# A change to a kernel

A Trainium2 kernel in raw Bass. Each change is traced through the code before it is run; then its result is given, and at the end why.

## The inputs

From the reference program:

~~~python
kernel_name = 'mk_gnn_ffn_d1_gnn_r32_4f9da9'
~~~

The reference program's inputs, by name, type and shape:

~~~text
x: float32 [3125, 256]
src: int32 [53125]
dst: int32 [53125]
L0_gnn_W_self: float32 [256, 256]
L0_gnn_W_neigh: float32 [256, 256]
L0_gnn_b: float32 [256]
L0_ffn_gate_w: float32 [256, 16]
L0_ffn_gate_b: float32 [16]
L0_ffn_w1: float32 [16, 256, 512]
L0_ffn_b1: float32 [16, 512]
L0_ffn_w2: float32 [16, 512, 256]
L0_ffn_b2: float32 [16, 256]
L0_ffn_gamma: float32 [256]
L0_ffn_beta: float32 [256]
~~~

## The kernel

This version passes the check below. Parts that the changes do not touch are left out, as marked.

~~~python
import concourse.bass as bass
from concourse import mybir
from contextlib import ExitStack
N = 3125
D = 256
E = 53125
NEXP = 16
F = 512
EPS = 1e-5
P = 128
KC = D // P
FC = F // P
BT = 125
NB = N // BT
GB = 5
NG = NB // GB
GT = GB * BT
ET = -(-E // P)
TPR = 8
ER = ET // TPR
ETP = ET + 8
QT = 4
QR = 4
RING = QT * QR
NIT = ET // RING
LAG = 2
AGGW = N + P + 9
FAR = 1.0e6
NWIN = -(-N // P)
WSS = 16.0
WS1 = 16.0
WS2 = 64.0
NITEM = NEXP + (2 * N - NEXP) // P
SKIP = 1 << 20
ARENA = 7680
NTHR = -(-N // P)
def build(nc, x, src, dst, w_self, w_neigh, gnn_b, gate_w, gate_b, w1, b1, w2, b2, gamma, beta, out):
    f32, f16, i32, u32 = mybir.dt.float32, mybir.dt.float16, mybir.dt.int32, mybir.dt.uint32
    ALU = mybir.AluOpType
    ACT = mybir.ActivationFunctionType
    AX = mybir.AxisListType
    ctx = ExitStack()
    with ctx:
        def sb(name, shape, dt=f32):
            return ctx.enter_context(nc.sbuf_tensor(name, shape, dt))
        def sem(name):
            return ctx.enter_context(nc.semaphore(name))
        def dram(name, shape, dt=f32):
            return nc.dram_tensor(name, shape, dt, kind="Internal").ap()
        h_tab = dram("h_tab", [N, 2 * D], f16)
        xh_tab = dram("xh_tab", [N, 2 * D], f16)
        xx_tab = dram("xx_tab", [N, 2 * D])
        z_tab = dram("z_tab", [2 * N, D])
        W1 = sb("W1", [P, NEXP, 2, KC, F], f16)
        W2 = sb("W2", [P, NEXP, 2, FC, D], f16)
        AGG = sb("AGG", [P, KC + 1, AGGW])
        ident = sb("ident", [P, P])
        ident16 = sb("ident16", [P, P], f16)
        iota = sb("iota", [P, P])
        iotap = sb("iotap", [P, 1])
        iota16 = sb("iota16", [P, P], f16)
        ones16 = sb("ones16", [P, P], f16)
        bias_one = sb("bias_one", [1, BT])
        lower = sb("lower", [BT, BT])
        lower16 = sb("lower16", [BT, BT], f16)
        ws = sb("ws", [P, 2, KC, D], f16)
        wn = sb("wn", [P, KC, D])
        gw = sb("gw", [P, KC, NEXP])
# ... lines 69 to 84 left out
        def part(words):
            a = at[0]
            at[0] += words
            assert at[0] <= ARENA, at[0]
            return arena[:, a:a + words]
        pro = W2[:, :, :, :, :].rearrange("p e s c f -> p (e s c f)").bitcast(f32)
        X = pro[0:BT, 0:NB * D].rearrange("p (b d) -> p b d", d=D)
        H = pro[0:BT, NB * D:2 * NB * D].rearrange("p (b d) -> p b d", d=D)
        pr1 = W1[:, :, :, :, :].rearrange("p e s c f -> p (e s c f)").bitcast(f32)
        H16 = pr1[0:BT, 0:NB * D].bitcast(f16).rearrange("p (b a d) -> p b a d", a=2, d=D)
        o = NB * D
        L = TPR * P
# ... lines 97 to 117 left out
        assert o + 420 + KC * D <= NEXP * 2 * KC * F // 2
        msg = part(RING * D).bitcast(f16).rearrange("p (q u a d) -> p q u a d", u=QT, a=2, d=D)
        oh = part(2 * QT * P // 2).bitcast(f16).rearrange("p (h u c) -> p h u c", u=QT, c=P)
        wstg1 = W1[:, NEXP - 1, :, :, :].rearrange("p s c f -> p (s c f)").bitcast(f32)
        wstg2 = W2[:, NEXP - 1, :, :, :].rearrange("p s c f -> p (s c f)").bitcast(f32)
# ... lines 123 to 125 left out
        stage = part(RING).bitcast(i32).rearrange("p (h u) -> p h u", u=QT)
        hx_h = part(D).bitcast(f16).rearrange("p (a d) -> p a d", d=D)
        hx_x = part(D)
        hT = part(2 * KC * BT // 2).bitcast(f16).rearrange("p (a k t) -> p a k t", a=2, k=KC)
        deg = part(BT)
        meanT = part(KC * BT).rearrange("p (k t) -> p k t", t=BT)
        xx = part(2 * D).rearrange("p (a d) -> p a d", d=D)
        xh = part(D).bitcast(f16).rearrange("p (a d) -> p a d", d=D)
        xtT = part(KC * BT).rearrange("p (k t) -> p k t", t=BT)
        stats = part(6)[0:BT, :]
# ... lines 136 to 138 left out
        BK = NB * 2
        CH = BK // NG
# ... lines 141 to 143 left out
        agg_f = AGG[:, :, :].rearrange("p k c -> p (k c)")
        gT = agg_f[0:NEXP, 0:N].rearrange("p (b t) -> p b t", t=BT)
        AFTER_GT = N + 1
        ag = [AFTER_GT]
        def spare(words):
            a = ag[0]
            ag[0] += words
            assert ag[0] <= (KC + 1) * AGGW, ag[0]
            return agg_f[:, a:a + words]
        wt = spare(NB * 2)[0:BT, :].rearrange("p (b k) -> p b k", k=2)
        dl = spare(NB)[0:BT, :]
        e1 = spare(NB)[0:BT, :]
        oh2 = spare(NB * 2 * NEXP)[0:BT, :].rearrange("p (b k e) -> p b k e", k=2, e=NEXP)
        prod = spare(NB * 2 * NEXP)[0:BT, :].rearrange("p (b k e) -> p b k e", k=2, e=NEXP)
        gates = spare(NB * NEXP)[0:BT, :].rearrange("p (b e) -> p b e", e=NEXP)
        ohs, incl, excl, keep = [spare(NEXP * NB // 2)[0:BT, :].bitcast(f16) for _ in range(4)]
        posb_w = spare(NEXP * NB)
        posb = posb_w[0:BT, :]
        tokf = spare(NB * 2)[0:BT, :].rearrange("p (b k) -> p b k", k=2)
        slotf = spare(BK)[0:BT, :]
        rowf, itemf, wts = [spare(BK)[0:BT, :] for _ in range(3)]
        sloti = spare(BK)[0:BT, :].bitcast(i32)
        pv = [spare(CH * 2 * NITEM)[0:BT, :].rearrange("p (j a i) -> p j a i", a=2, i=NITEM) for _ in range(2)]
        eq = [z.rearrange("p b k e -> p (b k e)")[:, 0:CH * NITEM].rearrange("p (j i) -> p j i", i=NITEM) for z in (prod, oh2)]
        skip = posb_w[:, 0:NITEM]
        thr = spare(NTHR)
        cmp1 = posb_w[:, 0:NEXP * NTHR].rearrange("p (e k) -> p e k", k=NTHR)
        cnt, ntile, pincl, cmp2, scr = [spare(NEXP) for _ in range(5)]
        at[0] = 0
        xsr = part(4 * D).rearrange("p (s w) -> p s w", w=D)
        idx = part(4).bitcast(i32)
        xT = part(2 * 2 * KC * P // 2).bitcast(f16).rearrange("p (s a k t) -> p s a k t", s=2, a=2, k=KC)
        meta = part(4 * 2).rearrange("p (s w) -> p s w", w=2)
        b1e = part(2 * FC).rearrange("p (s c) -> p s c", c=FC)
        hr = part(2 * F).rearrange("p (s t) -> p s t", t=F)
        hh = part(2 * F // 2).bitcast(f16).rearrange("p (s t) -> p s t", t=F)
        hl = part(2 * F // 2).bitcast(f16).rearrange("p (s t) -> p s t", t=F)
        yo = part(4 * D).rearrange("p (s d) -> p s d", d=D)
        WPLACE = 2 * KC * F + 4 * FC * D
        agg_w = agg_f[:, AFTER_GT:AFTER_GT + WPLACE].bitcast(f16)
        w1e = agg_w[:, 0:4 * KC * F].rearrange("p (s a k f) -> p s a k f", s=2, a=2, k=KC)
        w2e = agg_w[:, 4 * KC * F:2 * WPLACE].rearrange("p (s a c d) -> p s a c d", s=4, a=2, c=FC)
# ... lines 186 to 195 left out
        Z = [z.rearrange("p (b k d) -> p b k d", k=2, d=D) for z in late[0:NG]]
        late = late[NG:]
        Y = [late[c // 2][:, c % 2 * GB * D:(c % 2 + 1) * GB * D].rearrange("p (b d) -> p b d", d=D) for c in range(NG)]
# ... lines 199 to 207 left out
        PS = ctx.enter_context(nc.psum_tensor("PS", [P, 8, 512], f32))
        p_agg = [PS[:, b * (KC + 1):(b + 1) * (KC + 1), 0:P] for b in range(2)]
        p_hT = PS[:, 6, 0:KC * P].bitcast(f16).rearrange("p (a k t) -> p a k t", a=2, k=KC)
        p_xT = PS[:, 6, KC * P:2 * KC * P].rearrange("p (k t) -> p k t", t=P)
        p_x1 = PS[0:BT, 7, 0:D]
        p_lg = PS[0:BT, 7, D:D + NEXP]
        p_pos = PS[0:BT, 0, 0:NEXP * NB]
        p_gT = PS[0:NEXP, 1:8, :].rearrange("p n (h t) -> p (n h) t", t=P)
        p_cnt = PS[:, 1, 0:NEXP]
        p_item = PS[0:1, 7, 2 * P:2 * P + NITEM]
        p_meta = PS[:, 0, 0:2 * NITEM].rearrange("p (a i) -> p a i", a=2)
        p_x16 = [PS[:, s, 0:256].bitcast(f16).rearrange("p (a k t) -> p a k t", a=2, k=KC) for s in range(2)]
        p_h = [PS[:, 2 + s, :] for s in range(2)]
        p_y = [PS[:, 4 + s, 0:D] for s in range(2)]
# ... lines 222 to 276 left out
        tok_made = sem("tok_made")
        slots_made = sem("slots_made")
        oh_row_made = sem("oh_row_made")
        pv_made = sem("pv_made")
        eq_made = sem("eq_made")
        gate_step = sem("gate_step")
        chunk_done = sem("chunk_done")
        tok_of_made = sem("tok_of_made")
        meta_of_made = sem("meta_of_made")
        idx_made = sem("idx_made")
        gates_made = sem("gates_made")
        gT_made = sem("gT_made")
        gT_copied = sem("gT_copied")
        tail_loaded = sem("tail_loaded")
        delta = sem("delta")
# ... lines 292 to 297 left out
        items_ready = sem("items_ready")
        xs_in = [sem(f"xs_in{s}") for s in range(4)]
        x16_made = sem("x16_made")
        x16_copied = sem("x16_copied")
        meta_taken = sem("meta_taken")
# ... lines 303 to 320 left out
        POOL_LOW = 3
        BANKED = [slice(b, min(b + 2, GB)) for b in range(0, GB, 2)]
        HT = TPR // 2
        x_b = x.rearrange("(c b p) d -> c p b d", p=BT, b=GB)
        h_b = h_tab.rearrange("(c b p) d -> c p b d", p=BT, b=GB)
        DMA = 16
        def carry(engine):
            engine.sem_inc(waits_passed, 1)
        def counted_link(engine, signal, base):
            n = [0]
            def link(ins, alone=False):
                n[0] += 1
                ins.then_inc(signal, 1)
                engine.wait_ge(signal, base + n[0])
                if alone:
                    carry(engine)
            return link, n
        def rsqrt(v, link, var, tmp, y):
            link(v.tensor_scalar(tmp[0], var, EPS, None, ALU.add))
            link(v.tensor_scalar(tmp[1].bitcast(i32), tmp[0].bitcast(i32), 1, None, ALU.logical_shift_right))
            link(v.tensor_scalar(y.bitcast(i32), tmp[1].bitcast(i32), -1.0, float(0x5F3759DF), ALU.mult, ALU.add))
            for _ in range(3):
                link(v.scalar_tensor_tensor(tmp[1], y, -0.5, y, ALU.mult, ALU.mult))
                link(v.tensor_tensor(tmp[1], tmp[1], tmp[0], ALU.mult))
                link(v.scalar_tensor_tensor(y, tmp[1], 1.5, y, ALU.add, ALU.mult))
        def run_item(job, n, ahead, m):
            k = n + ahead
            if m is not None:
                job(k % 4, m + k // 4)
            elif 0 <= k < NITEM:
                job(k % 4, k // 4)
        block = ctx.enter_context(nc.Block())
        SPANS = [(0, LAG, "both", None), (LAG, LAG + 1, "both", "first"), (LAG + 1, NEXP - 1, "both", "block"),
                 (NEXP - 1, NEXP, "last w1", "block"), (NEXP, NIT - 1, None, "block"), (NIT - 1, NIT, None, "last")]
        LATE = [(0, 1, None, False, False), (1, LAG + 1, "both", False, False), (LAG + 1, LAG + 2, "both", True, False),
                (LAG + 2, NEXP, "both", True, True), (NEXP, NEXP + 1, "last w1", True, True), (NEXP + 1, NIT, None, True, True)]
        @block.sync
        def _(sp):
# ... lines 359 to 366 left out
            for t, a in ((wsf, w_self.rearrange("(k p) d -> p k d", p=P)),
                         (wnf, w_neigh.rearrange("(k p) d -> p k d", p=P)),
                         (gw[:, :, :], gate_w.rearrange("(k p) e -> p k e", p=P)),
                         (brow[:, :], gnn_b.rearrange("(a d) -> a d", a=1)),
                         (gb_b[:, :], gate_b.rearrange("(a d) -> a d", a=1).to_broadcast([BT, NEXP])),
                         (beta_b[:, :], beta.rearrange("(a d) -> a d", a=1).to_broadcast([BT, D])),
                         (b1rows, b1.rearrange("e (c f) -> (e c) f", f=P))):
                sp.dma_start(t, a).then_inc(const_loaded, DMA)
# ... lines 375 to 388 left out
            def block_load(j):
                sp.wait_ge(hT_made, j + 1)
                sp.dma_start(hx_h[0:BT, :, :], h_tab[bass.ds(j * BT, BT), :].rearrange("p (a d) -> p a d", a=2)).then_inc(hxh_loaded, DMA)
                sp.wait_ge(x1_made, j + 1)
                sp.dma_start(hx_x[0:BT, :], x[bass.ds(j * BT, BT), :]).then_inc(hxx_loaded, DMA)
            def block_store(j):
                sp.wait_ge(x1_ready, j + 1)
                sp.dma_start(xx_tab[bass.ds(j * BT, BT), :].rearrange("p (a d) -> p a d", a=2), xx[0:BT, :, :]).then_inc(xx_stored, DMA)
                sp.wait_ge(xt_lo, j + 1)
                carry(sp)
                sp.dma_start(xh_tab[bass.ds(j * BT, BT), :].rearrange("p (a d) -> p a d", a=2), xh[0:BT, :, :]).then_inc(xh_stored, DMA)
# ... lines 400 to 413 left out
                        block_load(i - LAG)
                    if own in ("block", "last"):
                        block_store(i - LAG - 1)
            block_load(NB - 1)
            block_store(NB - 2)
            block_store(NB - 1)
            sp.wait_ge(logits_out, NB)
            sp.wait_ge(xx_stored, (NB + 1) * DMA)
            sp.wait_ge(xh_stored, (NB + 1) * DMA)
            sp.dma_start(wstg3.rearrange("p (c d) -> p c d", d=D),
                         w2[NEXP - 1, :, :].rearrange("(c p) d -> p c d", p=P)).then_inc(w2_loaded, DMA)
            def xx_load(q):
                sp.dma_start(XX3[q][0:BT, :, :, :],
                             xx_tab[q * GT:(q + 1) * GT, :].rearrange("(b p) (a d) -> p b a d", p=BT, a=2)).then_inc(zx_loaded[q], DMA)
            sp.wait_ge(w2_lo, NEXP + 1)
            sp.wait_ge(gT_copied, 1)
            xx_load(0)
            sp.dma_start(b2s, b2).then_inc(tail_loaded, DMA)
            sp.dma_start(gamma_b, gamma.rearrange("(a d) -> a d", a=1).to_broadcast([BT, D])).then_inc(tail_loaded, DMA)
            sp.wait_ge(w2_copied, NITEM)
            xx_load(1)
            for s in range(4):
                sp.wait_ge(yo_out[s], NITEM // 4 * DMA)
            for q in range(NG):
                if q >= 2:
                    xx_load(q)
                sp.dma_start(Z[q][0:BT, :, :, :],
                             z_tab[2 * q * GT:2 * (q + 1) * GT, :].rearrange("(b p k) d -> p b k d", p=BT, k=2)).then_inc(zx_loaded[q], DMA)
            for q in range(NG):
                sp.wait_ge(out_ready, q + 1)
                sp.dma_start(out_b[q], Y[q][0:BT, :, :]).then_inc(out_stored, DMA)
            sp.wait_ge(out_stored, NG * DMA)
        @block.gpsimd
        def _(pool):
# ... lines 448 to 450 left out
            g.iota(need[0:1, 1:ER + 1], [[BT, NIT], [0, 2]], base=-BT * (LAG - 1), channel_multiplier=0,
                   allow_small_or_imprecise_dtypes=True).then_inc(consts_made, 1)
            g.memset(ident[:, :], 0.0).then_inc(consts_made, 1)
            g.memset(lower[:, :], 0.0).then_inc(consts_made, 1)
            g.memset(bias_one[:, :], WSS).then_inc(consts_made, 1)
# ... lines 456 to 458 left out
            pool.wait_ge(consts_made, 8)
            g.affine_select(out=ident[:, :], in_=ident[:, :], compare_op=ALU.not_equal, fill=1.0,
                            base=0, pattern=[[-1, P]], channel_multiplier=1).then_inc(consts_made, 1)
            g.affine_select(out=lower[:, :], in_=lower[:, :], compare_op=ALU.is_ge, fill=1.0,
                            base=0, pattern=[[-1, BT]], channel_multiplier=1).then_inc(consts_made, 1)
            g.tensor_copy(iota16[:, :], iota[:, :]).then_inc(consts_made, 1)
            pool.wait_ge(consts_made, 11)
            g.tensor_copy(ident16[:, :], ident[:, :]).then_inc(consts_made, 1)
            g.tensor_copy(lower16[:, :], lower[:, :]).then_inc(consts_made, 1)
            pool.wait_ge(edges_loaded, 6 * DMA)
# ... lines 469 to 481 left out
                        carry(pool)
                        for j in range(TPR):
                            g.indirect_dma_start(msg[:, j // QT, j % QT, :, :].rearrange("p a d -> p (a d)"), None, h_tab[:, :],
                                                 bass.IndirectOffsetOnAxis(ap=stage[:, j // QT, j % QT:j % QT + 1], axis=0)
                                                 ).then_inc(fb_gathered[j], DMA)
            with pool.Fori(0, NIT) as i:
                for s in range(QR):
                    pool.wait_ge(stage_ready, QR * i + s + 1)
                    carry(pool)
                    for u in range(QT):
                        g.indirect_dma_start(msg[:, s, u, :, :].rearrange("p a d -> p (a d)"), None, h_tab[:, :],
                                             bass.IndirectOffsetOnAxis(ap=stage[:, s, u:u + 1], axis=0)
                                             ).then_inc(gathered[s], DMA)
            pool.wait_ge(mean_made, NB)
            g.iota(tokf, [[2 * BT, NB], [1, 2]], base=1, channel_multiplier=2, allow_small_or_imprecise_dtypes=True).then_inc(tok_made, 1)
            pool.wait_ge(slots_made, 1)
            g.tensor_tensor(oh2, oh2, wt.unsqueeze(3).to_broadcast([BT, NB, 2, NEXP]), ALU.mult).then_inc(gate_step, 1)
            pool.wait_ge(gate_step, 1)
            g.tensor_tensor(gates, oh2[:, :, 0, :], oh2[:, :, 1, :], ALU.add).then_inc(gates_made, 1)
            pool.wait_ge(tok_made, 1)
            tok1 = tokf.rearrange("p b k -> p (b k)")
            for c in range(NG):
                js = slice(c * CH, (c + 1) * CH)
                pool.wait_ge(eq_made, c + 1)
                if c >= 2:
                    pool.wait_ge(chunk_done, c - 1)
                g.tensor_tensor(pv[c % 2][:, :, 0, :], eq[c % 2], tok1[:, js].unsqueeze(2).to_broadcast([BT, CH, NITEM]), ALU.mult).then_inc(pv_made, 1)
                g.tensor_tensor(pv[c % 2][:, :, 1, :], eq[c % 2], wts[:, js].unsqueeze(2).to_broadcast([BT, CH, NITEM]), ALU.mult).then_inc(pv_made, 1)
            def fetch(s, m):
                n = 4 * m + s
                pool.wait_ge(x16_copied, n + 1)
                carry(pool)
                g.tensor_copy(idx[:, s:s + 1], tok_of[:, bass.ds(n, 1)]).then_inc(idx_made, 1)
                pool.wait_ge(idx_made, n + 1)
                carry(pool)
                g.indirect_dma_start(xsr[:, s, :].bitcast(f16), None, xh_tab[:, :],
                                     bass.IndirectOffsetOnAxis(ap=idx[:, s:s + 1], axis=0)).then_inc(xs_in[s], DMA)
            def take(s, m):
                if not (isinstance(m, int) and m == 0):
                    pool.wait_ge(yo_out[s], DMA * m)
                carry(pool)
                g.tensor_copy(meta[:, s, :], meta_of[:, bass.ds(4 * m + s, 1), :].rearrange("p n w -> p (n w)")).then_inc(meta_taken, 1)
            def send(s, m):
                pool.wait_ge(yo_ready, 4 * m + s + 3)
                carry(pool)
                g.indirect_dma_start(z_tab[:, :], bass.IndirectOffsetOnAxis(ap=meta[:, s, 0:1].bitcast(i32), axis=0),
                                     yo[:, s, :], None, bounds_check=2 * N - 1, oob_is_err=False).then_inc(yo_out[s], DMA)
            def pool_step(n, m=None):
                for job, ahead in ((fetch, 6), (send, 0), (take, 2)):
                    run_item(job, n, ahead, m)
            pool.wait_ge(tok_of_made, 1)
            pool.wait_ge(meta_of_made, 2)
            for n in range(-6, 4):
                pool_step(n)
            with pool.Fori(1, NITEM // 4 - 2) as m:
                for s in range(4):
                    pool_step(s, m)
            for n in range(NITEM - 8, NITEM):
                pool_step(n)
            def add_x1(q):
                pool.wait_ge(scaled, q + 1)
                g.tensor_tensor(Y[q][0:BT, :, :], Y[q][0:BT, :, :], XX3[q][0:BT, :, 0, :], ALU.add).then_inc(out_ready, 1)
            def add_z(q):
                pool.wait_ge(zx_loaded[q], 2 * DMA)
                for bs in BANKED:
                    g.tensor_tensor(Z[q][0:BT, bs, 0, :], Z[q][0:BT, bs, 0, :], Z[q][0:BT, bs, 1, :], ALU.add).then_inc(z_added, 1)
            for q in range(NG - 1):
                add_z(q)
            add_x1(0)
# ... lines 551 to 554 left out
        def _(act):
# ... lines 556 to 576 left out
            def stage_quad(i, s):
                act.wait_ge(quads_done, QR * i + s + 1)
                a.activation(stage[:, s, :], srcT[:, bass.ds(RING * i + QT * s, QT)], ACT.Copy).then_inc(stage_ready, 1)
            def hT_out(j):
                act.wait_ge(hT_made, j + 2)
                a.activation(hT, p_hT[:, :, :, 0:BT], ACT.Copy).then_inc(hT_copied, 1)
            def xt_high(j):
                act.wait_ge(xt_made, j + 1)
                act.wait_ge(xh_stored, DMA * (j + 1))
                a.activation(xh[0:BT, 0, :], xx[0:BT, 1, :], ACT.Copy).then_inc(xt_hi, 1)
            def xtT_out(j):
                act.wait_ge(xtT_made, j + 1)
                a.activation(xtT, p_xT[:, :, 0:BT], ACT.Copy).then_inc(xtT_copied, 1)
# ... lines 590 to 623 left out
            a.activation(W2[:, NEXP - 1, 0, :, :].rearrange("p c d -> p (c d)"), wstg3, ACT.Copy, scale=WS2).then_inc(w2_hi, 1)
            act.wait_ge(gT_made, 1)
            a.activation(gT, p_gT[:, 0:NB, 0:BT], ACT.Copy).then_inc(gT_copied, 1)
            def x_out(s, m):
                n = 4 * m + s
                act.wait_ge(x16_made, n + 1)
                act.wait_ge(l1_done, n + 1)
                a.activation(xT[:, s % 2, :, :, :], p_x16[s % 2], ACT.Copy).then_inc(x16_copied, 1)
            def relu(s, m):
                n = 4 * m + s
                act.wait_ge(l1_done, n + 3)
                act.wait_ge(w1_copied, n + 1)
                act.wait_ge(h_split, n + 1)
                for c in range(FC):
                    ins = a.activation(hr[:, s % 2, c * P:(c + 1) * P], p_h[s % 2][:, c * P:(c + 1) * P], ACT.Relu,
                                       bias=b1e[:, s % 2, c:c + 1], scale=1.0 / WS1)
                ins.then_inc(relu_done, 1)
            def high(s, m):
                n = 4 * m + s
                act.wait_ge(relu_done, n + 3)
                act.wait_ge(l2_done, n + 1)
                a.activation(hh[:, s % 2, :], hr[:, s % 2, :], ACT.Copy).then_inc(hi_split, 1)
            def weigh(s, m):
                n = 4 * m + s
                act.wait_ge(l2_done, n + 3)
                act.wait_ge(meta_taken, n + 1)
                if not (isinstance(m, int) and m == 0):
                    act.wait_ge(yo_out[s], DMA * m)
                a.activation(yo[:, s, :], p_y[s % 2], ACT.Copy, scale=meta[:, s, 1:2]).then_inc(yo_ready, 1)
            act.wait_ge(items_ready, 1)
            act.sem_inc(relu_done, 2)
            act.sem_inc(yo_ready, 2)
            act.sem_inc(x16_copied, 4)
            def act_step(n, m=None):
                for job, ahead in ((x_out, 3), (relu, 2), (high, 2), (weigh, 0)):
                    run_item(job, n, ahead, m)
# ... lines 660 to 673 left out
        def _(pe):
# ... lines 675 to 677 left out
            for j in range(TPR):
                t.transpose(PS[:, j, 0:ER], srowf[:, j * P:(j + 1) * P], ident[0:ER, 0:ER])
                t.transpose(PS[:, j, P:P + ER], drowf[:, j * P:(j + 1) * P], ident[0:ER, 0:ER])
            t.transpose(PS[0:1, 0, 2 * P:2 * P + ER], bmin, ident[0:ER, 0:ER])
            t.transpose(PS[0:1, 1, 2 * P:2 * P + ER], bad, ident[0:ER, 0:ER])
            pe.wait_ge(const_loaded, 7 * DMA)
            ins = t.transpose(PS[:, 2, 2 * P:2 * P + NEXP * FC], b1rows, ident[0:NEXP * FC, 0:NEXP * FC])
            ins.then_inc(edge_T, 1)
            pe.wait_ge(edge_out, 6)
            pe.sem_inc(quads_done, QR)
            def tile_sums(bank, s, u, h, first, last):
                p = p_agg[bank]
                for k in range(KC):
                    for a in range(2):
                        t.matmul(p[:, k, :], msg[:, s, u, a, k * P:(k + 1) * P], oh[:, h, u, :],
                                 start=(first and a == 0), stop=(last and a == 1))
                return t.matmul(p[:, KC, :], ones16[:, :], oh[:, h, u, :], start=first, stop=last)
# ... lines 695 to 705 left out
            def turn_h(j):
                pe.wait_ge(hxh_loaded, DMA * (j + 1))
                for a in range(2):
                    for k in range(KC):
                        ins = t.transpose(p_hT[:, a, k, 0:BT], hx_h[0:BT, a, k * P:(k + 1) * P], ident16[0:BT, 0:BT])
                ins.then_inc(hT_made, 1)
            def x1_sum(j):
                pe.wait_ge(hT_copied, j + 1)
                pe.wait_ge(x1_made, j + 1)
                t.matmul(p_x1, bias_one[:, :], brow[:, :], start=True, stop=False)
                for ha, wa in ((0, 0), (1, 0), (0, 1)):
                    for k in range(KC):
                        t.matmul(p_x1, hT[:, ha, k, :], ws[:, wa, k, :], start=False, stop=False)
                pe.wait_ge(mean_made, j + 1)
                for k in range(KC):
                    ins = t.matmul(p_x1, meanT[:, k, :], wn[:, k, :], start=False, stop=(k == KC - 1))
                ins.then_inc(x1_summed, 1)
            def turn_xt(j):
                pe.wait_ge(xt_made, j + 1)
                for k in range(KC):
                    ins = t.transpose(p_xT[:, k, 0:BT], xx[0:BT, 1, k * P:(k + 1) * P], ident[0:BT, 0:BT])
                ins.then_inc(xtT_made, 1)
            def gate(j):
                pe.wait_ge(xtT_copied, j + 1)
                for k in range(KC):
                    ins = t.matmul(p_lg, xtT[:, k, :], gw[:, k, :], start=(k == 0), stop=(k == KC - 1))
                ins.then_inc(logits, 1)
# ... lines 733 to 754 left out
            turn_xt(NB - 1)
            gate(NB - 1)
            pe.wait_ge(ohs_made, 1)
            t.matmul(p_cnt, ones16[0:BT, :], incl.rearrange("p (e b) -> p e b", b=NB)[:, :, NB - 1], start=True, stop=True).then_inc(counted, 1)
            t.matmul(p_pos, lower16[:, :], ohs, start=True, stop=False)
            t.matmul(p_pos, ones16[0:BT, 0:BT], excl, start=False, stop=True).then_inc(pos_made, 1)
            pe.wait_ge(item_cols, 1)
            t.transpose(p_item, scr[0:NITEM, 0:1], ident[0:NITEM, 0:NITEM]).then_inc(item_T, 1)
            for c in range(NG):
                pe.wait_ge(oh_row_made, c + 1)
                pe.wait_ge(pv_made, 2 * (c + 1))
                for j in range(CH):
                    ins = t.matmul(p_meta, oh_row[:, c * CH + j, :], pv[c % 2][:, j, :, :],
                                   start=(c == 0 and j == 0), stop=(c == NG - 1 and j == CH - 1))
                ins.then_inc(chunk_done, 1)
            pe.wait_ge(gates_made, 1)
            pe.wait_ge(items_ready, 1)
            for b in range(NB):
                ins = t.transpose(p_gT[:, b, 0:BT], gates[:, b, :], ident[0:BT, 0:BT])
            ins.then_inc(gT_made, 1)
            def turn(s, m):
                n = 4 * m + s
                pe.wait_ge(xs_in[s], DMA * (m + 1))
                pe.wait_ge(x16_copied, n + 3)
                v = xsr[:, s, :].bitcast(f16).rearrange("p (a k h) -> p a k h", a=2, k=KC)
                for h in range(2):
                    for k in range(KC):
                        ins = t.transpose(p_x16[s % 2][:, h, k, :], v[:, h, k, :], ident16[:, :])
                ins.then_inc(x16_made, 1)
            def up(s, m):
                n = 4 * m + s
                pe.wait_ge(w1_copied, n + 1)
                pe.wait_ge(x16_copied, n + 5)
                pe.wait_ge(relu_done, n + 1)
                for c in range(FC):
                    terms = [(wa, xa, k) for wa, xa in ((0, 0), (0, 1), (1, 0)) for k in range(KC)]
                    for y, (wa, xa, k) in enumerate(terms):
                        ins = t.matmul(p_h[s % 2][:, c * P:(c + 1) * P], w1e[:, s % 2, wa, k, c * P:(c + 1) * P],
                                       xT[:, s % 2, xa, k, :], start=(y == 0), stop=(y == len(terms) - 1))
                ins.then_inc(l1_done, 1)
            def down(s, m):
                n = 4 * m + s
                pe.wait_ge(w2_copied, n + 1)
                pe.wait_ge(h_split, n + 3)
                pe.wait_ge(yo_ready, n + 1)
                terms = [(h, wa, c) for h, wa in ((hh, 0), (hh, 1), (hl, 0)) for c in range(FC)]
                for y, (h, wa, c) in enumerate(terms):
                    ins = t.matmul(p_y[s % 2], h[:, s % 2, c * P:(c + 1) * P], w2e[:, s, wa, c, :],
                                   start=(y == 0), stop=(y == len(terms) - 1))
                ins.then_inc(l2_done, 1)
            pe.wait_ge(items_ready, 1)
            pe.wait_ge(gT_copied, 1)
            pe.sem_inc(l1_done, 2)
            pe.sem_inc(l2_done, 2)
            def pe_step(n, m=None):
                for job, ahead in ((turn, 3), (up, 2), (down, 0)):
                    run_item(job, n, ahead, m)
            for n in range(-3, 4):
                pe_step(n)
            with pe.Fori(1, NITEM // 4 - 1) as m:
                for s in range(4):
                    pe_step(s, m)
            for n in range(NITEM - 4, NITEM):
                pe_step(n)
            pe.wait_ge(tail_loaded, 2 * DMA)
            pe.wait_ge(yo_ready, NITEM + 2)
            for q in range(NG):
                s = q % 2
# ... lines 823 to 825 left out
                for b in range(GB):
                    pe.wait_ge(z_added, len(BANKED) * q + b // 2 + 1)
                    t.matmul(p_sum[s][:, b, :], ident[0:BT, 0:BT], XX3[q][0:BT, b, 1, :], start=True, stop=False)
                    t.matmul(p_sum[s][:, b, :], ident[0:BT, 0:BT], Z[q][0:BT, b, 0, :], start=False, stop=False)
                    ins = t.matmul(p_sum[s][:, b, :], gT[:, GB * q + b, :], b2s, start=False, stop=True)
                    if b % 2 == 1 or b == GB - 1:
                        ins.then_inc(summed, 1)
        @block.vector
        def _(dve):
# ... lines 835 to 858 left out
            for c in range(NG):
                for b in range(c * GB, (c + 1) * GB):
                    ins = v.tensor_scalar(H[:, b, :], X[:, b, :], mv0[:, b, 0:1], rstd0[:, b:b + 1], ALU.subtract, ALU.mult)
                ins.then_inc(h_made, 1)
            for c in range(POOL_LOW, NG):
# ... lines 864 to 867 left out
            dve.wait_ge(const_loaded, 7 * DMA)
            v.tensor_scalar(wn[:, :, :], wnf, WSS, None, ALU.mult).then_inc(edge_out, 1)
            link(v.tensor_scalar(ws[:, 0, :, :], wsf, WSS, None, ALU.mult))
            v.scalar_tensor_tensor(ws[:, 1, :, :], wsf, WSS, ws[:, 0, :, :], ALU.mult, ALU.subtract).then_inc(edge_out, 1)
            dve.wait_ge(edge_out, 6)
            dve.wait_ge(consts_made, 14)
# ... lines 874 to 880 left out
            def onehots(r, h, signal):
                v.tensor_tensor(oh[:, h, :, :], iota16[:, :].unsqueeze(1).to_broadcast([P, QT, P]),
                                relT[:, bass.ds(TPR * r + QT * h, QT)].unsqueeze(2).to_broadcast([P, QT, P]),
                                ALU.is_equal).then_inc(signal, 1)
            flag = dve.value_load(irregular[0:1, 0:1], min_val=0, max_val=1)
            with dve.If(flag == 1):
                dve.sem_inc(fb_done, 1)
                dve.sem_inc(fb_moved, 1)
                with dve.Fori(0, NWIN) as w:
                    with dve.Fori(0, ER) as r:
# ... lines 891 to 897 left out
                        win = AGG[:, :, bass.ds(base, P)]
                        v.tensor_tensor(win, win, p_agg[0], ALU.add).then_inc(fb_done, 1)
                    dve.wait_ge(fb_done, ER * w + ER + 1)
                    v.tensor_scalar(relT[:, 0:ET], relT[:, 0:ET], -float(P), None, ALU.add).then_inc(fb_moved, 1)
                    v.tensor_scalar(base_row[0:1, :], base_row[0:1, :], float(P), float(N), ALU.add, ALU.min).then_inc(fb_moved, 1)
                dve.wait_ge(fb_moved, 2 * NWIN + 1)
                v.memset(relT[:, 0:ET], FAR).then_inc(fb_moved, 1)
                dve.wait_ge(fb_moved, 2 * NWIN + 2)
            def quad_onehots(r, h, ahead):
                if ahead is not None:
                    dve.wait_ge(quads_done, ahead + 1 + QR)
                onehots(r, h, oh_ready)
            def add(i, g):
                r = 2 * i + g
                base = dve.value_load(base_row[0:1, bass.ds(r, 1)], min_val=0, max_val=N)
                dve.wait_ge(quads_done, 2 * r + 2 + QR)
                dve.wait_ge(adds_done, r + 2)
                win = AGG[:, :, bass.ds(base, P)]
                v.tensor_tensor(win, win, p_agg[g], ALU.add).then_inc(adds_done, 1)
            dve.sem_inc(adds_done, 2)
            quad_onehots(0, 0, None)
            quad_onehots(0, 1, None)
            def mean(j):
                link, _ = counted_link(dve, deg_step, 2 * j)
                link(v.tensor_scalar_max(deg, AGG[:, KC, bass.ds(j * BT, BT)], 1.0), alone=True)
                link(v.reciprocal(deg, deg))
                v.tensor_tensor(meanT, AGG[:, 0:KC, bass.ds(j * BT, BT)], deg.unsqueeze(1).to_broadcast([P, KC, BT]),
                                ALU.mult).then_inc(mean_made, 1)
            LN_STEPS = 15
            def x1_norm(j):
                link, n = counted_link(dve, ln_step, LN_STEPS * j)
                x1, xt = xx[0:BT, 0, :], xx[0:BT, 1, :]
                dve.wait_ge(x1_summed, j + 1)
                dve.wait_ge(hxx_loaded, DMA * (j + 1))
                dve.wait_ge(xx_stored, DMA * (j + 1))
                v.scalar_tensor_tensor(x1, p_x1, 1.0 / WSS, hx_x[0:BT, :], ALU.mult, ALU.add).then_inc(x1_made, 1)
                dve.wait_ge(x1_made, j + 2)
                carry(dve)
                link(v.bn_stats(stats, x1), alone=True)
                link(v.bn_aggr(mv, stats))
                rsqrt(v, link, mv[:, 1:2], tmp, rstd)
                v.tensor_scalar(xt, x1, mv[:, 0:1], rstd, ALU.subtract, ALU.mult).then_inc(xt_made, 1)
                dve.wait_ge(xt_made, j + 1)
                v.tensor_tensor(x1, x1, beta_b[:, :], ALU.add).then_inc(x1_ready, 1)
                dve.sem_inc(ln_step, LN_STEPS - n[0])
            def xt_low(j):
                dve.wait_ge(xt_hi, j + 1)
                v.tensor_tensor(xh[0:BT, 1, :], xx[0:BT, 1, :], xh[0:BT, 0, :], ALU.subtract).then_inc(xt_lo, 1)
            def gate_out(j):
                dve.wait_ge(logits, j + 1)
                v.tensor_tensor(lg[:, :], p_lg, gb_b[:, :], ALU.add).then_inc(logits_out, 1)
                dve.wait_ge(logits_out, j + 1)
                dve.wait_ge(top_out, 2 * j + 2)
                carry(dve)
                v.max(m8[:, :], lg[:, :]).then_inc(top_step, 1)
                dve.wait_ge(top_step, 2 * j + 1)
                carry(dve)
                v.max_index(i8[:, :], m8[:, :], lg[:, :]).then_inc(top_step, 1)
                v.tensor_copy(val[:, bass.ds(j, 1), :].rearrange("p b k -> p (b k)"), m8[:, 0:2]).then_inc(top_out, 1)
                dve.wait_ge(top_step, 2 * j + 2)
                v.tensor_copy(idxf[:, bass.ds(j, 1), :].rearrange("p b k -> p (b k)"), i8[:, 0:2]).then_inc(top_out, 1)
            dve.sem_inc(top_out, 2)
            for lo, hi, weights, own in SPANS:
                with dve.Fori(lo, hi) as i:
                    quad_onehots(2 * i + 1, 0, QR * i)
                    quad_onehots(2 * i + 1, 1, QR * i + 1)
                    add(i, 0)
                    if own:
                        dve.wait_ge(adds_done, 2 * i + 3)
# ... lines 967 to 971 left out
                    if weights == "both":
                        dve.wait_ge(w1_hi, i + 1)
                        w = W1[:, bass.ds(i, 1), :, :, :].rearrange("p e a k f -> p (e a) (k f)")
                        v.scalar_tensor_tensor(w[:, 1, :], wstg1, WS1, w[:, 0, :], ALU.mult, ALU.subtract).then_inc(w1_lo, 1)
                    if weights == "last w1":
                        dve.wait_ge(w1_hi, NEXP)
                        w = W1[:, NEXP - 1, :, :, :].rearrange("p a k f -> p a (k f)")
                        v.scalar_tensor_tensor(w[:, 1, :], wstg2, WS1, w[:, 0, :], ALU.mult, ALU.subtract).then_inc(w1_lo, 1)
                    if own in ("block", "last"):
                        gate_out(i - LAG - 1)
                    if own == "last":
                        x1_norm(i - LAG)
                    else:
                        quad_onehots(2 * i + 2, 1, QR * i + 3)
                    add(i, 1)
                    if weights == "both":
                        dve.wait_ge(w2_hi, i + 1)
                        w = W2[:, bass.ds(i, 1), :, :, :].rearrange("p e a c d -> p (e a) (c d)")
                        v.scalar_tensor_tensor(w[:, 1, :], wstg2, WS2, w[:, 0, :], ALU.mult, ALU.subtract).then_inc(w2_lo, 1)
                    if own and own != "last":
                        x1_norm(i - LAG)
            dve.wait_ge(adds_done, ER + 2)
            mean(NB - 1)
            xt_low(NB - 2)
            gate_out(NB - 2)
            dve.wait_ge(mean_made, NB)
            link, n1 = counted_link(dve, dve_step, n0[0])
            by_expert = lambda ap: ap.rearrange("p (e b) -> p e b", b=NB)
            v.tensor_scalar(thr, iota[:, 0:NTHR], float(P), None, ALU.mult)
            link(v.memset(keep, 1.0))
            link(v.memset(by_expert(keep)[:, :, 0], 0.0))
            x1_norm(NB - 1)
            xt_low(NB - 1)
            gate_out(NB - 1)
            dve.wait_ge(top_out, 2 * NB + 2)
            v.tensor_tensor(dl, val[:, :, 1], val[:, :, 0], ALU.subtract).then_inc(delta, 1)
            link(v.tensor_tensor(oh2, iota[0:BT, 0:NEXP].unsqueeze(1).unsqueeze(1).to_broadcast([BT, NB, 2, NEXP]),
                                 idxf[:, :, :].unsqueeze(3).to_broadcast([BT, NB, 2, NEXP]), ALU.is_equal))
            link(v.tensor_tensor(by_expert(ohs), oh2[:, :, 0, :].rearrange("p b e -> p e b"),
                                 oh2[:, :, 1, :].rearrange("p b e -> p e b"), ALU.add))
            link(v.tensor_tensor_scan(incl, keep, ohs, 0.0, ALU.mult, ALU.add))
            v.tensor_tensor(excl, incl, ohs, ALU.subtract).then_inc(ohs_made, 1)
            dve.wait_ge(expd, 1)
            link(v.tensor_scalar_add(dl, e1, 1.0))
            link(v.reciprocal(wt[:, :, 0], dl))
            link(v.tensor_tensor(wt[:, :, 1], e1, wt[:, :, 0], ALU.mult))
            link(v.tensor_scalar(wts, wt.rearrange("p b k -> p (b k)"), 1.0 / WS2, None, ALU.mult))
            dve.wait_ge(counted, 1)
            link(v.tensor_copy(cnt, p_cnt))
            link(v.tensor_tensor(cmp1, cnt.unsqueeze(2).to_broadcast([P, NEXP, NTHR]),
                                 thr.unsqueeze(1).to_broadcast([P, NEXP, NTHR]), ALU.is_gt))
            link(v.tensor_reduce(ntile, cmp1, AX.X, ALU.add))
            link(v.tensor_tensor_scan(pincl, ones16[:, 0:NEXP], ntile, 0.0, ALU.mult, ALU.add))
            link(v.tensor_tensor(cmp2, pincl, ntile, ALU.subtract))
            link(v.tensor_scalar(cmp2, cmp2, float(P), None, ALU.mult))
            dve.wait_ge(pos_made, 1)
            link(v.tensor_tensor(by_expert(posb), by_expert(p_pos), cmp2[0:BT, :].unsqueeze(2).to_broadcast([BT, NEXP, NB]), ALU.add))
            link(v.tensor_tensor(prod, oh2, by_expert(posb).rearrange("p e b -> p b e").unsqueeze(2).to_broadcast([BT, NB, 2, NEXP]), ALU.mult))
            link(v.tensor_reduce(slotf.rearrange("p (b k) -> p b k", k=2), prod, AX.X, ALU.add))
            link(v.tensor_copy(sloti, slotf))
            link(v.tensor_scalar(sloti, sloti, P.bit_length() - 1, None, ALU.logical_shift_right))
            link(v.tensor_copy(itemf, sloti))
            dve.wait_ge(quads_done, 2 * ER + QR)
            dve.wait_ge(xx_stored, (NB + 1) * DMA)
            dve.wait_ge(xh_stored, (NB + 1) * DMA)
            v.scalar_tensor_tensor(rowf, itemf, -float(P), slotf, ALU.mult, ALU.add).then_inc(slots_made, 1)
            dve.wait_ge(slots_made, 1)
            link(v.tensor_scalar(cmp2, pincl, iotap[:, :], None, ALU.is_le))
            link(v.tensor_reduce(scr[:, 2:3], cmp2, AX.X, ALU.add))
            v.tensor_scalar_min(scr[:, 0:1], scr[:, 2:3], float(NEXP - 1)).then_inc(item_cols, 1)
            for c in range(NG):
                js = slice(c * CH, (c + 1) * CH)
                if c == 1:
                    dve.wait_ge(gates_made, 1)
                if c >= 2:
                    dve.wait_ge(pv_made, 2 * (c - 1))
                v.tensor_tensor(eq[c % 2], iota[0:BT, 0:NITEM].unsqueeze(1).to_broadcast([BT, CH, NITEM]),
                                itemf[:, js].unsqueeze(2).to_broadcast([BT, CH, NITEM]), ALU.is_equal).then_inc(eq_made, 1)
                v.tensor_tensor(oh_row[:, js, :], iota[0:BT, :].unsqueeze(1).to_broadcast([BT, CH, P]),
                                rowf[:, js].unsqueeze(2).to_broadcast([BT, CH, P]), ALU.is_equal).then_inc(oh_row_made, 1)
                if c == 0:
                    dve.wait_ge(item_T, 1)
                    v.tensor_copy(items[:, 0:NITEM], p_item).then_inc(items_ready, 1)
            dve.wait_ge(chunk_done, NG)
            link(v.tensor_scalar(tok_of[:, 0:NITEM], p_meta[:, 0, :], -1.0, 0.0, ALU.add, ALU.max))
            v.tensor_scalar(tok_of[:, 0:NITEM], tok_of[:, 0:NITEM], 1, None, ALU.logical_shift_right).then_inc(tok_of_made, 1)
            link(v.tensor_scalar(skip, p_meta[:, 0, :], 0.5, float(SKIP), ALU.is_lt, ALU.mult))
            v.scalar_tensor_tensor(meta_of[:, 0:NITEM, 0].bitcast(i32), p_meta[:, 0, :], -1.0, skip, ALU.add, ALU.add).then_inc(meta_of_made, 1)
            v.tensor_copy(meta_of[:, 0:NITEM, 1], p_meta[:, 1, :]).then_inc(meta_of_made, 1)
            dve.wait_ge(w2_hi, NEXP)
            w = W2[:, NEXP - 1, :, :, :].rearrange("p a c d -> p a (c d)")
            v.scalar_tensor_tensor(w[:, 1, :], wstg3, WS2, w[:, 0, :], ALU.mult, ALU.subtract).then_inc(w2_lo, 1)
            dve.wait_ge(items_ready, 1)
            base2 = n0[0] + n1[0]
            def load_w(s, m):
                n = 4 * m + s
                e = dve.value_load(items[0:1, bass.ds(n, 1)], min_val=0, max_val=NEXP - 1)
                dve.wait_ge(l1_done, n + 1)
                dve.wait_ge(relu_done, n + 1)
                v.tensor_copy(b1e[:, s % 2, :], b1T[:, bass.ds(e * FC, FC)])
                v.tensor_copy(w1e[:, s % 2, :, :, :].rearrange("p a k f -> p (a k f)"),
                              W1[:, bass.ds(e, 1), :, :, :].rearrange("p e a k f -> p (e a k f)")).then_inc(w1_copied, 1)
                if not (isinstance(m, int) and m == 0):
                    dve.wait_ge(l2_done, 4 * (m - 1) + s + 3)
                v.tensor_copy(w2e[:, s, :, :, :].rearrange("p a c d -> p (a c d)"),
                              W2[:, bass.ds(e, 1), :, :, :].rearrange("p e a c d -> p (e a c d)")).then_inc(w2_copied, 1)
            def split(s, m):
                n = 4 * m + s
                dve.wait_ge(hi_split, n + 1)
                v.tensor_tensor(hl[:, s % 2, :], hr[:, s % 2, :], hh[:, s % 2, :], ALU.subtract).then_inc(h_split, 1)
            dve.wait_ge(gT_made, 1)
            dve.wait_ge(w2_lo, NEXP + 1)
            dve.sem_inc(h_split, 2)
            def dve_step_of(n, m=None):
                for job, ahead in ((load_w, 3), (split, 2)):
                    run_item(job, n, ahead, m)
# ... lines 1088 to 1096 left out
            for q in range(NG + 1):
                if q < NG:
# ... lines 1099 to 1106 left out
                    rsqrt(v, link, mv3[s][:, :, 1], tmp3, rstd3[s])
                    v.scalar_tensor_tensor(nmr3[s], mv3[s][:, :, 0], -1.0, rstd3[s], ALU.mult, ALU.mult).then_inc(stats_made, 1)
                if q >= 1:
                    y = Y[q - 1][0:BT, :, :]
                    dve.wait_ge(normed, q)
                    v.tensor_tensor(y, y, gamma_b[:, :].unsqueeze(1).to_broadcast([BT, GB, D]), ALU.mult).then_inc(scaled, 1)
_INS = ["x", "src", "dst", "L0_gnn_W_self", "L0_gnn_W_neigh", "L0_gnn_b", "L0_ffn_gate_w", "L0_ffn_gate_b",
        "L0_ffn_w1", "L0_ffn_b1", "L0_ffn_w2", "L0_ffn_b2", "L0_ffn_gamma", "L0_ffn_beta"]
def kernel(**inputs):
# ... lines 1116 to 1121 left out
    for name in _INS:
        a = np.ascontiguousarray(inputs[name])
        arrays[f"in_{name}"] = a
        args.append(nc.dram_tensor(f"in_{name}", a.shape, mb.dt.from_np(a.dtype), kind="ExternalInput").ap())
    args.append(nc.dram_tensor("out_0", (N, D), mb.dt.float32, kind="ExternalOutput").ap())
# ... lines 1127 to 1130 left out
~~~

## The check

Each version is built for the chip and then run in the instruction-level simulator with its race detector on. The run must end, and the outputs must be finite and agree with the reference within bounds. A version can fail by a data race, a semaphore race, a deadlock, NaN or inf, wrong values, a read of memory that it has not written, or a refusal by the build. The simulator fills memory that was never written with NaN and refuses most reads of bytes that still belong to an earlier tile.

## Change 1, to the kernel above

~~~diff
--- before.py
+++ after.py
@@ -156,7 +156,8 @@
         oh2 = spare(NB * 2 * NEXP)[0:BT, :].rearrange("p (b k e) -> p b k e", k=2, e=NEXP)
         prod = spare(NB * 2 * NEXP)[0:BT, :].rearrange("p (b k e) -> p b k e", k=2, e=NEXP)
         gates = spare(NB * NEXP)[0:BT, :].rearrange("p (b e) -> p b e", e=NEXP)
-        ohs, incl, excl, keep = [spare(NEXP * NB // 2)[0:BT, :].bitcast(f16) for _ in range(4)]
+        running = spare(2 * NEXP * NB)
+        ohs, incl, excl, keep = [running[0:BT, c * NEXP * NB // 2:(c + 1) * NEXP * NB // 2].bitcast(f16) for c in range(4)]
         posb_w = spare(NEXP * NB)
         posb = posb_w[0:BT, :]
         tokf = spare(NB * 2)[0:BT, :].rearrange("p (b k) -> p b k", k=2)
@@ -164,7 +165,8 @@
         rowf, itemf, wts = [spare(BK)[0:BT, :] for _ in range(3)]
         sloti = spare(BK)[0:BT, :].bitcast(i32)
         pv = [spare(CH * 2 * NITEM)[0:BT, :].rearrange("p (j a i) -> p j a i", a=2, i=NITEM) for _ in range(2)]
-        eq = [z.rearrange("p b k e -> p (b k e)")[:, 0:CH * NITEM].rearrange("p (j i) -> p j i", i=NITEM) for z in (prod, oh2)]
+        eq = [z[:, 0:CH * NITEM].rearrange("p (j i) -> p j i", i=NITEM)
+              for z in (prod.rearrange("p b k e -> p (b k e)"), running[0:BT, :])]
         skip = posb_w[:, 0:NITEM]
         thr = spare(NTHR)
         cmp1 = posb_w[:, 0:NEXP * NTHR].rearrange("p (e k) -> p e k", k=NTHR)
@@ -426,7 +428,7 @@
                 sp.dma_start(XX3[q][0:BT, :, :, :],
                              xx_tab[q * GT:(q + 1) * GT, :].rearrange("(b p) (a d) -> p b a d", p=BT, a=2)).then_inc(zx_loaded[q], DMA)
             sp.wait_ge(w2_lo, NEXP + 1)
-            sp.wait_ge(gT_copied, 1)
+            sp.wait_ge(x16_made, 4)
             xx_load(0)
             sp.dma_start(b2s, b2).then_inc(tail_loaded, DMA)
             sp.dma_start(gamma_b, gamma.rearrange("(a d) -> a d", a=1).to_broadcast([BT, D])).then_inc(tail_loaded, DMA)
@@ -494,10 +496,6 @@
                                              ).then_inc(gathered[s], DMA)
             pool.wait_ge(mean_made, NB)
             g.iota(tokf, [[2 * BT, NB], [1, 2]], base=1, channel_multiplier=2, allow_small_or_imprecise_dtypes=True).then_inc(tok_made, 1)
-            pool.wait_ge(slots_made, 1)
-            g.tensor_tensor(oh2, oh2, wt.unsqueeze(3).to_broadcast([BT, NB, 2, NEXP]), ALU.mult).then_inc(gate_step, 1)
-            pool.wait_ge(gate_step, 1)
-            g.tensor_tensor(gates, oh2[:, :, 0, :], oh2[:, :, 1, :], ALU.add).then_inc(gates_made, 1)
             pool.wait_ge(tok_made, 1)
             tok1 = tokf.rearrange("p b k -> p (b k)")
             for c in range(NG):
@@ -507,6 +505,10 @@
                     pool.wait_ge(chunk_done, c - 1)
                 g.tensor_tensor(pv[c % 2][:, :, 0, :], eq[c % 2], tok1[:, js].unsqueeze(2).to_broadcast([BT, CH, NITEM]), ALU.mult).then_inc(pv_made, 1)
                 g.tensor_tensor(pv[c % 2][:, :, 1, :], eq[c % 2], wts[:, js].unsqueeze(2).to_broadcast([BT, CH, NITEM]), ALU.mult).then_inc(pv_made, 1)
+                if c == 0:
+                    g.tensor_tensor(oh2, oh2, wt.unsqueeze(3).to_broadcast([BT, NB, 2, NEXP]), ALU.mult).then_inc(gate_step, 1)
+                    pool.wait_ge(gate_step, 1)
+                    g.tensor_tensor(gates, oh2[:, :, 0, :], oh2[:, :, 1, :], ALU.add).then_inc(gates_made, 1)
             def fetch(s, m):
                 n = 4 * m + s
                 pool.wait_ge(x16_copied, n + 1)
@@ -530,8 +532,9 @@
                 for job, ahead in ((fetch, 6), (send, 0), (take, 2)):
                     run_item(job, n, ahead, m)
             pool.wait_ge(tok_of_made, 1)
-            pool.wait_ge(meta_of_made, 2)
             for n in range(-6, 4):
+                if n == -2:
+                    pool.wait_ge(meta_of_made, 2)
                 pool_step(n)
             with pool.Fori(1, NITEM // 4 - 2) as m:
                 for s in range(4):
@@ -767,11 +770,12 @@
                     ins = t.matmul(p_meta, oh_row[:, c * CH + j, :], pv[c % 2][:, j, :, :],
                                    start=(c == 0 and j == 0), stop=(c == NG - 1 and j == CH - 1))
                 ins.then_inc(chunk_done, 1)
-            pe.wait_ge(gates_made, 1)
-            pe.wait_ge(items_ready, 1)
-            for b in range(NB):
-                ins = t.transpose(p_gT[:, b, 0:BT], gates[:, b, :], ident[0:BT, 0:BT])
-            ins.then_inc(gT_made, 1)
+                if c == 0:
+                    pe.wait_ge(gates_made, 1)
+                    pe.wait_ge(items_ready, 1)
+                    for b in range(NB):
+                        ins = t.transpose(p_gT[:, b, 0:BT], gates[:, b, :], ident[0:BT, 0:BT])
+                    ins.then_inc(gT_made, 1)
             def turn(s, m):
                 n = 4 * m + s
                 pe.wait_ge(xs_in[s], DMA * (m + 1))
@@ -804,6 +808,7 @@
                 ins.then_inc(l2_done, 1)
             pe.wait_ge(items_ready, 1)
             pe.wait_ge(gT_copied, 1)
+            pe.wait_ge(meta_of_made, 2)
             pe.sem_inc(l1_done, 2)
             pe.sem_inc(l2_done, 2)
             def pe_step(n, m=None):
@@ -993,13 +998,13 @@
             dve.wait_ge(adds_done, ER + 2)
             mean(NB - 1)
             xt_low(NB - 2)
-            gate_out(NB - 2)
             dve.wait_ge(mean_made, NB)
             link, n1 = counted_link(dve, dve_step, n0[0])
             by_expert = lambda ap: ap.rearrange("p (e b) -> p e b", b=NB)
             v.tensor_scalar(thr, iota[:, 0:NTHR], float(P), None, ALU.mult)
             link(v.memset(keep, 1.0))
             link(v.memset(by_expert(keep)[:, :, 0], 0.0))
+            gate_out(NB - 2)
             x1_norm(NB - 1)
             xt_low(NB - 1)
             gate_out(NB - 1)
@@ -1041,8 +1046,6 @@
             v.tensor_scalar_min(scr[:, 0:1], scr[:, 2:3], float(NEXP - 1)).then_inc(item_cols, 1)
             for c in range(NG):
                 js = slice(c * CH, (c + 1) * CH)
-                if c == 1:
-                    dve.wait_ge(gates_made, 1)
                 if c >= 2:
                     dve.wait_ge(pv_made, 2 * (c - 1))
                 v.tensor_tensor(eq[c % 2], iota[0:BT, 0:NITEM].unsqueeze(1).to_broadcast([BT, CH, NITEM]),
~~~

### Trace

1. Hunks in order.
 - `running = spare(2 * NEXP * NB)` replaces four spares; `ohs, incl, excl, keep` become slices of it.
 - `eq[1]` moves from `oh2` to `running`.
 - SP waits `x16_made` 4 instead of `gT_copied` 1 before `xx_load(0)`.
 - Pool loses the `slots_made` wait, and both gate products move after the `c == 0` pair of `pv`.
 - Pool's `meta_of_made` wait moves to `n == -2`.
 - PE's gate transposes (banks 1 to 7) move into chunk 0, inside the open `p_meta` group (bank 0).
 - PE gains a `meta_of_made` 2 wait before the expert steps.
 - `gate_out(NB - 2)` moves behind the `thr` and `keep` writes.
 - DVE loses `wait_ge(gates_made, 1)` at c = 1.

2. Shapes. NB=25, NEXP=16, BK=50, CH=10, NITEM=16+6234//128=64. `running` is 800 words, as the four spares of 200 were. Slices start at 0, 200, 400 and 600, each 400 f16. `eq[1]` takes 640 of the 800 words. The spare total from 3126 adds 6265 and ends at 9391, below 9786, unchanged.

3. Does `eq[1]` overwrite something still needed? It covers `ohs`, `incl`, `excl` and 40 words of `keep`. PE reads `incl` for `p_cnt` (increment `counted`), and `ohs` and `excl` for `p_pos` (increment `pos_made`). DVE waits for both long before the chunk loop. `keep` is read only by the scan, which is linked. At c = 3, DVE waits `pv_made` 4, so Pool has finished both reads of c = 1's `eq[1]`. At c = 2, `pv_made` 2 frees `prod`; at c = 4 the value is 6.

4. Are Pool's inputs ready without `slots_made`? Pool waits `eq_made` 1. On DVE that increment follows `wait_ge(slots_made, 1)`, and `wt`, `wts` and the last DVE read of `oh2` (the `prod` product) were all completed through `link`. The in-place `oh2` product therefore meets no open DVE read. The removed DVE wait at c = 1 protected `oh2` as `eq[1]`; nothing on DVE touches `oh2` there now. The RAW from `oh2` to `gates` keeps its `gate_step` wait. `gates` has its own 400 words.

5. Chunk 0 on PE. It needs `oh_row_made` 1 and `pv_made` 2, runs ten matmuls into `p_meta` (bank 0, columns 0:128), then waits `gates_made` 1 and `items_ready` 1. Can this lock? Pool's gate ops need only `eq_made` 1. DVE reaches `items_ready` after `item_T`, which PE issued before the loop. No cycle.

6. Does a transpose disturb the open `p_meta` sum? `p_gT` is `PS[0:NEXP, 1:8, :]`: 25 slots of 128 columns fill banks 1 to 6 and slot 0 of bank 7. The Trainium skill's PSUM page limits a `first_mm` clear to the bank of the output, so bank 0's bits stay and chunks 1 to 4 keep adding. `start` is true only for c = 0, j = 0.

7. Who else uses banks 1 to 7 then? DVE read `p_cnt` (bank 1) under `link`. `p_item` (bank 7) is read before `items_ready`. `p_lg` and `p_x1` are consumed before `ohs_made`. Bank 6's `p_xT` was copied before `gate(NB - 1)` through `xtT_copied`, and `p_hT` before `x1_sum`. `p_agg` reads ended with `adds_done`. ACT's copy of `gT` now runs beside PE's chunk matmuls, but on banks 1 to 7 against bank 0; DVE reads of `p_meta` are in bank 0 also. No bank is shared.

8. ACT's copy writes `agg_f[0:16, 0:3125]` earlier, while DVE and Pool work from word 3126 up. Old `AGG` readers ended with `mean_made` NB. The definitions of `oh_row`, `items`, `tok_of` and `meta_of` are left out. `oh_row` has 50*128 = 6400 elements per partition. Held as f32 it could not fit in the 3125 `gT` words; its dtype and placement are not shown.

9. Bank 0 reuse: turn(0) writes `p_x16[0]` in bank 0 columns 0:256, over `p_meta`. Formerly Pool's late fetch held it back; now fetches start after `tok_of_made` while DVE still reads `p_meta`. The added `pe.wait_ge(meta_of_made, 2)` closes it: both increments belong to the last readers of `p_meta`, on in-order DVE. Bank 1 for `p_x16[1]` is protected by `gT_copied`.

10. Early fetches. Steps n = -6 to -3 run fetch 0 to 3 with `x16_copied` at least 1, 2, 3, 4, covered by ACT's `sem_inc(x16_copied, 4)`. They read `tok_of` only, finished at `tok_of_made`. They write `xsr` and `idx` in the arena; `tok_of_made` follows `chunk_done` NG, so all PE reads of `oh_row` are over, wherever it lies. The first `take` is k = 0 at n = -2, exactly where the `meta_of_made` wait stands.

11. SP. `gT_copied` alone would no longer imply that the chunks are done; does `x16_made` 4 come without SP's help? turn(2) needs `x16_copied` 5 from x_out(0) (`l1_done` 1, already 2). turn(3) needs 6 from x_out(1) (`l1_done` 2). Before turn(3) come up(0) and up(1), needing `w1_copied` 1 and 2, `relu_done` 1 and 2 (preset 2) and `x16_copied` 5 and 6. load_w(0) and load_w(1) need `l1_done` and `relu_done` up to 2, and `gT_made`, `w2_lo` 17. The last `w2_lo` needs `wstg3`, loaded by SP earlier. down(0) comes after turn(3). So 4 is reached with no dependence on `xx_load(0)`. It implies PE passed `gT_copied` and `meta_of_made`, so it is later than the old gate. Only PE increments `x16_made`; no ambiguity.

12. load_w(0) writes `w1e` from word 3126 over `wt`, `oh2`, `gates`, `running`. `gT_made` now fires early, yet it still ends the read of `gates`. The remaining reads, `pv` by PE and `eq`, `tokf`, `wts` by Pool, end before `chunk_done` NG, which DVE awaits above. `skip` is read by a DVE instruction before `wait_ge(w2_lo, NEXP + 1)`, whose increment is a later DVE instruction.

13. `gate_out(NB - 2)` move. `thr` and `keep` are written after `wait_ge(mean_made, NB)`, so the last `mean` reads of AGG are complete. `link` counts `dve_step`, which `gate_out` does not use. `gate_out(NB - 2)` stays ahead of `x1_norm(NB - 1)`, so `gate(NB - 1)`, behind the wait on `xt_made` in `turn_xt(NB - 1)`, keeps its order for bank 7. Lines 733 to 754 on PE are left out, but nothing now placed before `gate_out` waits for PE.

14. Weighing. No fault appears on the printed lines. The riskiest new access is turn(0) over `p_meta` in bank 0, closed by `pe.wait_ge(meta_of_made, 2)`; next is `xx_load(0)` over possibly shared bytes, closed by `x16_made` 4 behind the same wait. Residual risk lies in the hidden placement of `oh_row` and the late buffers. The forecast is a pass.

Verdict before the run: it passes the check (chance of passing: 88 in 100).

### Result

The version passed the check.

## Why change 1 passed

A near version failed with a data race:

~~~text
PsumBankConflict: PSUM bank conflict (core 0): PE WRITE(PS) and the earlier DVE READ(PS) both use PSUM bank 0, partitions 0-31, and nothing orders them: the earlier instruction is DVE instruction #990 and engine PE is only synchronized with DVE instructions through #987.
Prior Instruction I-4559 : DVE TensorCopy out=[dt.float32@meta_of_set+1:[[136, 128], [2, 64]]] in=[dt.float32@PS_set+64:[[4096, 128], [1, 64]]]  update:S[meta_of_made]++1
[cut]
~~~

From that version to this one:

~~~diff
--- before.py
+++ after.py
@@ -809,4 +809,5 @@
             pe.wait_ge(items_ready, 1)
             pe.wait_ge(gT_copied, 1)
+            pe.wait_ge(meta_of_made, 2)
             pe.sem_inc(l1_done, 2)
             pe.sem_inc(l2_done, 2)
~~~

The easiest place to break is PSUM bank 0. `p_meta` is `PS[:, 0, 0:2 * NITEM]`, and `turn` for item 0 transposes into `p_x16[0]`, which is `PS[:, 0, 0:256]`. In the kernel before the change, Pool waited for `meta_of_made` 2 before any fetch. `turn` waits for `xs_in`, so its transposes were ordered behind the last DVE reads of `p_meta`. The change lets fetches 0 to 3 start after `tok_of_made` and puts the Pool wait at `n == -2`. PE then needs its own order, and `pe.wait_ge(meta_of_made, 2)` gives it.

The near version lacks only that line. Its message names the DVE TensorCopy that updates `meta_of_made` and reads `PS_set+64`, which is `p_meta[:, 1, :]`, as DVE #990. PE was synchronized only through #987, likely the shift that signals `tok_of_made`: `skip`, the `scalar_tensor_tensor` and the copy follow it. The message does not print the PE write; it is likely the first `turn` transpose.

The deciding rule comes from the message and the Trainium skill's PSUM page: a write and a read by two engines in one bank and quadrant need an order between them. Disjoint columns would not help.

On a chip. No chip run of this version is shown, and a pass in the simulator leaves that open.

The trace in hindsight. The forecast was right. Step 9 decided it: it found `p_x16[0]` over `p_meta` and named the added PE wait. Step 12 misplaces one write: `w1e` slot 0 covers words 3126 to 4149, so it reaches `wt`, `oh2` and part of `prod`, but neither `gates` (4826 to 5225) nor `running` (5226 to 6025). In `load_w(0)` the copy into `w2e` slot 0, words 5174 to 6197, covers the end of `gates`, all of `running` and `skip`. The step's conclusion holds, because the reads it lists end before both copies. Recounted: 6265 spare words from 3126 end at 9391, below 9786; `eq[1]` takes 640 of 800 words; the 25 slots of `p_gT` end in slot 0 of bank 7; `turn` for item 3 needs `x16_copied` 6, met by `x_out(1)`. Step 8 left the placement of `oh_row` open and step 13 did not see all of PE's lines; the simulator pass settles both for the checker.

To carry over. When a change lets a gather start before a later signal, list every engine whose order came only through that gather. Each one that reuses a PSUM bank needs an order behind the bank's last reader, by its own wait or through the signal of an engine that has waited.
